# A change to a kernel

A Trainium2 kernel in raw Bass. Each change is traced through the code before it is run; then its result is given, and at the end why.

## The inputs

From the reference program:

~~~python
kernel_name = 'mk_seq_postln_d2_jaxref_r4_4921a9'
~~~

The reference program's inputs, by name, type and shape:

~~~text
L0_attn_x: float32 [8, 512, 256]
L0_attn_conv_w: float32 [3, 256, 4]
L0_attn_conv_b: float32 [3, 256]
L0_attn_wr_w: float32 [3, 256, 256]
L0_attn_wr_b: float32 [3, 256]
L0_attn_wi_w: float32 [3, 256, 256]
L0_attn_wi_b: float32 [3, 256]
L0_attn_log_a: float32 [3, 256]
L0_attn_wo_w: float32 [3, 256, 256]
L0_attn_norm_w: float32 [3, 256]
L0_attn_norm_out_w: float32 [256]
L0_ffn_Wg: float32 [256, 8]
L0_ffn_W1: float32 [8, 256, 512]
L0_ffn_W2: float32 [8, 512, 256]
L1_attn_Wq: float32 [256, 256]
L1_attn_Wk: float32 [256, 256]
L1_attn_Wv: float32 [256, 256]
L1_attn_rel_table: float32 [511, 16]
L1_attn_gamma: float32 [256]
L1_attn_beta: float32 [256]
L1_ffn_router_w: float32 [256, 16]
L1_ffn_router_b: float32 [16]
L1_ffn_w1: float32 [16, 256, 512]
L1_ffn_b1: float32 [16, 512]
L1_ffn_w2: float32 [16, 512, 256]
L1_ffn_b2: float32 [16, 256]
~~~

## The kernel

This version passes the check below. Parts that the changes do not touch are left out, as marked.

~~~python
from contextlib import ExitStack
import numpy as np
import concourse.bass as bass
from concourse import mybir
F32 = mybir.dt.float32
F32R = mybir.dt.float32r
I32 = mybir.dt.int32
ALU = mybir.AluOpType
ACT = mybir.ActivationFunctionType
AX = mybir.AxisListType
P = 128
B, S, D = 8, 512, 256
T = B * S
TILES = T // P
DC = D // P
BANK = 512
# ... lines 17 to 23 left out
class Stage:
    before = None
    def __init__(self, nc, ctx, tag):
        self.nc, self.ctx, self.tag, self.sems = nc, ctx, tag, []
        self.old, Stage.before = Stage.before, self
        self.held = ExitStack()
        ctx.callback(self.close)
    def close(self):
        if self.old is not None:
            self.old.held.close()
    def clear_old(self, pool):
        if self.old is not None:
            for sem in self.old.sems:
                pool.sem_clear(sem)
    def sb(self, name, shape, dt=F32):
        return self.ctx.enter_context(self.nc.sbuf_tensor(f"{self.tag}_{name}", shape, dt))
    def ps(self, name, shape=(P, BANK), dt=F32):
        return self.ctx.enter_context(self.nc.psum_tensor(f"{self.tag}_{name}", list(shape), dt))
    def sem(self, name):
        sem = self.held.enter_context(self.nc.semaphore(f"{self.tag}_{name}"))
        self.sems.append(sem)
        return sem
    def dge_sem(self, name):
        return self.nc.alloc_semaphore(f"{self.tag}_{name}")
class Chain:
    def __init__(self, eng, sem):
        self.eng, self.sem, self.n = eng, sem, 0
# ... lines 51 to 57 left out
PAD = 4
XCS = 3
def recurrent_layers(nc, xT, gate_w, cols, h_out):
    with ExitStack() as ctx:
        st = Stage(nc, ctx, "rec")
        H = st.sb("H", [P, DC, B, PAD + S])
# ... lines 64 to 76 left out
        M = st.sb("M", [P, DC, GB, S + 1])
# ... lines 78 to 108 left out
        s_out = st.sem("stored")
        block = ctx.enter_context(nc.Block())
        xv = xT.rearrange("(c p) (b s) -> p c b s", p=P, s=S)
        def where(u):
            return u // PAIRS, u % PAIRS
        @block.sync
        def _(sp):
            for g in range(PAIRS):
                for c in range(DC):
                    sp.dma_start(H[:, c, GB * g:GB * (g + 1), PAD:], xv[:, c, GB * g:GB * (g + 1)]).then_inc(s_x[g], 16)
                if g == 0:
                    sp.dma_start(CV[:].rearrange("p l c k -> p (l c k)"), cols).then_inc(s_cv, 16)
                if g < LAYERS:
                    for m in range(3):
                        sp.dma_start(W[:, g, m], gate_w[g, m].rearrange("(c p) o -> p c o", p=P)).then_inc(s_w[g], 16)
            hv = h_out.rearrange("(c p) (b s) -> p c b s", p=P, s=S)
            for g in range(PAIRS):
                sp.wait_ge(s_norm, DC * GB * ((LAYERS - 1) * PAIRS + g + 1))
                for c in range(DC):
                    sp.dma_start(hv[:, c, GB * g:GB * (g + 1)], H[:, c, GB * g:GB * (g + 1), PAD:]).then_inc(s_out, 16)
            sp.wait_ge(s_out, 16 * DC * PAIRS)
        @block.gpsimd
        def _(pool):
            nc.gpsimd.memset(H[:, :, :, 0:PAD], 0.0).then_inc(s_const, 1)
            nc.gpsimd.memset(M[:, :, :, 0:1], 0.0).then_inc(s_const, 1)
            nc.gpsimd.memset(floor[:], LOG_FLOOR).then_inc(s_const, 1)
            nc.gpsimd.memset(mean_w[:], 1.0 / D).then_inc(s_const, 1)
            nc.gpsimd.memset(eps[:], RMS_EPS).then_inc(s_const, 1)
# ... lines 137 to 281 left out
        def _(dve):
# ... lines 283 to 298 left out
            def decay(u):
# ... lines 300 to 311 left out
                nc.vector.tensor_tensor(RT[u % 2][:], M[:, :, :, 1:], M[:, :, :, 0:S], ALU.subtract).then_inc(s_d, 1)
# ... lines 313 to 356 left out
QT = 4
GROUPS = TILES // QT
T_LAG = 3
def join(nc, tag, x, ys, out, ident, *, yT=None, rms_w=None, affine=None, outT=None, router=None, logits=None, bufs=GROUPS,
         background=()):
    N = bufs
    with ExitStack() as ctx:
        st = Stage(nc, ctx, tag)
        X = [st.sb(f"X{k}", [P, QT, D]) for k in range(N)]
        Y = [st.sb(f"Y{k}", [P, QT, D]) for k in range(N)]
# ... lines 367 to 385 left out
        if router is not None:
            E = router.shape[1]
# ... lines 388 to 407 left out
        s_st = [st.sem(f"z_stored{k}") for k in range(N)]
# ... lines 409 to 412 left out
        block = ctx.enter_context(nc.Block())
        def tokens(a, q):
            return a.rearrange("(j p) d -> p j d", p=P)[:, QT * q:QT * (q + 1), :]
# ... lines 416 to 418 left out
        def _(sp):
            def load(q):
# ... lines 421 to 424 left out
                if q >= N:
                    sp.wait_ge(s_st[q % N], 16 * (q // N))
                    if transposed:
                        sp.wait_ge(s_zt, DC * (q - N + 1))
                sp.dma_start(X[q % N][:], tokens(x, q)).then_inc(s_x[q % N], 16)
                if ys is not None:
                    for dst, y in zip((Y, Y2)[0:len(ys)] if len(ys) > 1 else (Y,), ys):
                        sp.dma_start(dst[q % N][:], tokens(y, q)).then_inc(s_x[q % N], 16)
# ... lines 433 to 446 left out
            for q in range(GROUPS):
# ... lines 448 to 450 left out
                sp.dma_start(tokens(out, q), Y[q % N][:]).then_inc(s_st[q % N], 16)
# ... lines 452 to 454 left out
            for k in range(N):
                sp.wait_ge(s_st[k], 16 * GROUPS // N)
# ... lines 457 to 460 left out
        def _(pool):
            for k, value in enumerate((LN_EPS, RMS_EPS, affine[0] if affine is not None else LN_EPS)):
                nc.gpsimd.memset(eps[:, k:k + 1], value).then_inc(s_eps, 1)
            for dst, src, loaded in background:
                pool.dma_start(dst, src).then_inc(loaded, 16)
            st.clear_old(pool)
            if affine is not None:
                pool.wait_ge(s_w, 16 * weights)
                for q in range(GROUPS):
                    pool.wait_ge(s_x[q % N], loads * (q // N + 1))
                    nc.gpsimd.tensor_tensor(X[q % N][:], X[q % N][:], WB[:, 1:2].to_broadcast([P, QT, D]), ALU.add).then_inc(s_xb, 1)
            if ys is not None and len(ys) > 1:
                for q in range(GROUPS):
                    pool.wait_ge(s_x[q % N], loads * (q // N + 1))
                    nc.gpsimd.tensor_tensor(Y[q % N][:], Y[q % N][:], Y2[q % N][:], ALU.add).then_inc(s_y2, 1)
        @block.tensor
        def _(pe):
            def y_transposes(q):
                pe.wait_ge(s_yt_in[q % 2], 16 * (q // 2 + 1))
                for pair in range(QT // 2):
# ... lines 481 to 483 left out
                    for t in range(2):
                        j = 2 * pair + t
                        for c in range(DC):
                            at = t * D + c * P
# ... lines 488 to 497 left out
            def logit_products(q):
                pe.wait_ge(s_zc, DC * (q + 1))
                for j in range(QT):
                    for c in range(DC):
                        at = (QT * q + j) * E
# ... lines 503 to 515 left out
        def _(act):
# ... lines 517 to 519 left out
            def inverse_root(dst, src, bias, scale, done):
                own.after(nc.scalar.activation(dst, src, ACT.Ln, bias=bias, scale=scale))
                nc.scalar.activation(dst, dst, ACT.Exp, scale=-0.5).then_inc(done, 1)
# ... lines 523 to 541 left out
            def copies(q):
# ... lines 543 to 546 left out
                for c in range(DC):
                    act.wait_ge(s_zt, DC * q + c + 1)
                    nc.scalar.copy(ZT[q % 2][:, c], z_ps[c][:, 0:QT * P]).then_inc(s_zc, 1)
# ... lines 550 to 557 left out
        def _(dve):
            own = Chain(dve, s_dve)
            def moments(src, stat, out, q, done):
                for j in range(QT):
                    own.n += 1
                    nc.vector.bn_stats(stat[:, q % N, j], src[:, j]).then_inc(s_dve, 1)
# ... lines 564 to 577 left out
            def add(q):
# ... lines 579 to 584 left out
                if rms_w is not None:
                    dve.wait_ge(s_rstd1, q + 1)
                    if q >= N:
                        dve.wait_ge(s_st[k], 16 * (q // N))
# ... lines 589 to 624 left out
            if router is not None:
                dve.wait_ge(s_lg, GROUPS)
                nc.vector.tensor_copy(logits[:].rearrange("p j e -> p (j e)"), L_ps[:, 0:TILES * E]).then_inc(s_dve, 1)
def identity(nc, ident, s_zero):
    with nc.Block() as block:
        @block.gpsimd
        def _(pool):
            nc.gpsimd.memset(ident[:], 0.0).then_inc(s_zero, 1)
            pool.wait_ge(s_zero, 1)
            nc.gpsimd.affine_select(out=ident[:], in_=ident[:], compare_op=ALU.not_equal, fill=1.0, base=0,
                                    pattern=[[-1, P]], channel_multiplier=1)
F16 = mybir.dt.float16
SAME = 16
SLOTS_AT_ONCE = 4
# ... lines 639 to 644 left out
        def _(pool):
            nc.gpsimd.iota(C["iota"][:], [[1, C["iota"].shape[1]]], base=0, channel_multiplier=0,
                           allow_small_or_imprecise_dtypes=True)
            nc.gpsimd.iota(C["token"][:], [[P, TILES]], base=1, channel_multiplier=1, allow_small_or_imprecise_dtypes=True)
            nc.gpsimd.memset(C["ones"][:], 1.0).then_inc(s, 1)
            nc.gpsimd.memset(C["below"][:], 1.0).then_inc(s, 1)
            pool.wait_ge(s, 2)
            nc.gpsimd.affine_select(out=C["below"][:], in_=C["below"][:], compare_op=ALU.is_gt, fill=0.0, base=0,
                                    pattern=[[1, P]], channel_multiplier=-1)
            nc.gpsimd.iota(C["iota16"][:], [[1, C["iota16"].shape[1]]], base=0, channel_multiplier=0,
                           allow_small_or_imprecise_dtypes=True)
            nc.gpsimd.memset(C["same"][:], 1.0).then_inc(s, 1)
            pool.wait_ge(s, 3)
            nc.gpsimd.affine_select(out=C["same"][:], in_=C["same"][:], compare_op=ALU.is_ge, fill=0.0, base=0,
                                    pattern=[[-SAME, P // SAME], [0, SAME]], channel_multiplier=1).then_inc(s, 1)
            pool.wait_ge(s, 4)
            nc.gpsimd.affine_select(out=C["same"][:], in_=C["same"][:], compare_op=ALU.is_ge, fill=0.0, base=SAME - 1,
                                    pattern=[[SAME, P // SAME], [0, SAME]], channel_multiplier=-1)
BITS = 30
def route(nc, tag, E, K, C, logits, bias, comb_out, TOK, TE, background=(), zeroed=()):
    NT = slot_tiles(E, K)
    CAP = T // E
    with ExitStack() as ctx:
        st = Stage(nc, ctx, tag)
        big = [P, E, TILES]
        PR = st.sb("PR", big)
        V = st.sb("V", big)
# ... lines 672 to 678 left out
        LB = st.sb("LB", [P, TILES, E])
# ... lines 680 to 712 left out
        end = st.sb("end", [E, 1])
# ... lines 714 to 720 left out
        if K == 1:
            t_ps = [st.ps(f"t_ps{k}", (P, 2 * P)) for k in range(2)]
# ... lines 723 to 731 left out
        s_set = st.sem("patterns_set")
# ... lines 733 to 748 left out
        s_st = st.sem("weights_stored")
        s_dve = st.sem("dve_chain")
        block = ctx.enter_context(nc.Block())
# ... lines 752 to 756 left out
        def _(sp):
            if bias is not None:
                sp.dma_start(BI[:], bias.partition_broadcast(P)).then_inc(s_b, 16)
            if zeroed:
                sp.wait_ge(s_zeros, 1)
            for out in zeroed:
                for j in range(0, TILES, QT):
                    sp.dma_start(out[j * P:(j + QT) * P, :].rearrange("(j p) d -> p j d", p=P), zeros[:]).then_inc(s_clear, 16)
            sp.wait_ge(s_comb, 1)
            sp.dma_start(comb_out.rearrange("(j p) e -> p j e", p=P), CB[:]).then_inc(s_st, 16)
            sp.wait_ge(s_st, 16)
            if zeroed:
                sp.wait_ge(s_clear, 16 * TILES // QT * len(zeroed))
        @block.gpsimd
        def _(pool):
            if zeroed:
                nc.gpsimd.memset(zeros[:], 0.0).then_inc(s_zeros, 1)
            nc.gpsimd.memset(KEEP[:], 1.0).then_inc(s_set, 1)
            nc.gpsimd.iota(WE[:, :, 0], [[-1, E]], base=E, channel_multiplier=0, allow_small_or_imprecise_dtypes=True).then_inc(s_set, 1)
            nc.gpsimd.memset(onesE[:], 1.0).then_inc(s_set, 1)
            pool.wait_ge(s_set, 1)
            nc.gpsimd.memset(KEEP[:, :, 0:1], 0.0).then_inc(s_set, 1)
            for dst, src, loaded in background:
                pool.dma_start(dst, src).then_inc(loaded, 16)
            st.clear_old(pool)
        @block.scalar
        def _(act):
            act.wait_ge(s_sub, 1)
            nc.scalar.activation(LB[:], LB[:], ACT.Exp).then_inc(s_exp, 1)
            if K > 1:
                for g in range(TURNS):
                    act.wait_ge(s_loh, g + 1)
                    if g >= 2:
                        act.wait_ge(s_free, g - 1)
                    nc.scalar.activation(LTV[g % 2][:], LOH[g % 2][:], ACT.Identity, scale=TV[:, g:g + 1]).then_inc(s_ltv, 1)
        @block.tensor
        def _(pe):
# ... lines 794 to 798 left out
            def ranks(mask):
# ... lines 800 to 802 left out
                nc.tensor.matmul(tot_ps[:, 0:E * TILES], C["ones"][:], flat(mask), start=True, stop=True).then_inc(s_count, 1)
# ... lines 804 to 806 left out
                    mm = nc.tensor.transpose(t_ps[0][:, h * P:(h + 1) * P], PRH[:, h].rearrange("p e j -> p (e j)"), C["ident"][:])
# ... lines 808 to 815 left out
                        mm = nc.tensor.transpose(t_ps[k][:, h * P:(h + 1) * P], mask[:, h * P:(h + 1) * P], C["ident"][:])
# ... lines 817 to 830 left out
        def _(dve):
# ... lines 832 to 850 left out
            dve.wait_ge(s_set, 4)
# ... lines 852 to 854 left out
            if bias is not None:
                dve.wait_ge(s_b, 16)
                after(v.tensor_tensor(LB[:], logits[:], BI[:].unsqueeze(1).to_broadcast([P, TILES, E]), ALU.add))
                src = LB
            else:
                src = logits
            after(v.tensor_reduce(m1[:], src[:], AX.X, ALU.max))
            v.tensor_tensor(LB[:], src[:], m1[:].unsqueeze(2).to_broadcast([P, TILES, E]), ALU.subtract).then_inc(s_sub, 1)
# ... lines 863 to 866 left out
            if K == 1:
# ... lines 868 to 887 left out
                split = lambda t: t[:].rearrange("p e (h j) -> p e h j", h=2)
# ... lines 889 to 905 left out
            else:
# ... lines 907 to 917 left out
                v.tensor_tensor(CB[:], CB[:], m2[:].unsqueeze(2).to_broadcast([P, TILES, E]), ALU.mult).then_inc(s_comb, 1)
# ... lines 919 to 934 left out
            after(v.tensor_tensor(own_end[:], cumt[0:E], C["ident"][0:E, 0:E], ALU.mult))
            after(v.tensor_reduce(end[:], own_end[:], AX.X, ALU.add))
            v.tensor_scalar(past[:], C["iota"][0:E, 0:NT], end[:], None, ALU.is_ge).then_inc(s_past, 1)
            for g in range(TURNS):
                if g >= 2:
                    dve.wait_ge(s_free, g - 1)
                at = slice(g * SLOTS_AT_ONCE, (g + 1) * SLOTS_AT_ONCE)
# ... lines 942 to 945 left out
                if K == 1:
                    after(ins)
                    v.tensor_tensor(LTV[g % 2][:], LOH[g % 2][:], TV[:, at].unsqueeze(2).to_broadcast(low), ALU.mult).then_inc(s_ltv, 1)
# ... lines 949 to 966 left out
def experts(nc, tag, E, K, xe, TOK, TE, W1, W2, w_loaded, ident, outs, biases=None):
    NT = slot_tiles(E, K)
    R = 2 * SLOTS_AT_ONCE
    with ExitStack() as ctx:
        st = Stage(nc, ctx, tag)
# ... lines 972 to 975 left out
        Y = [st.sb(f"Y{r}", [P, D]) for r in range(R)]
# ... lines 977 to 997 left out
        block = ctx.enter_context(nc.Block())
        @block.sync
        def _(sp):
            if biases is not None:
                sp.dma_start(B1[:], biases[0].rearrange("e f -> (e f)").partition_broadcast(P)).then_inc(s_bias, 16)
                sp.dma_start(B2[:], biases[1].rearrange("e f -> (e f)").partition_broadcast(P)).then_inc(s_bias, 16)
# ... lines 1004 to 1037 left out
        def _(pe):
# ... lines 1039 to 1053 left out
            def hidden_transposes(n, r):
                pe.wait_ge(s_h, n + 1)
                wait(pe, s_ht, n - 1)
                for f in range(FC):
                    mm = nc.tensor.transpose(ht_ps[r % 2][:, f * P:(f + 1) * P], HB[r % 2][:, f * P:(f + 1) * P], ident[:])
# ... lines 1059 to 1089 left out
        def _(act):
            act.preload_act_table_set("gelu_and_others")
            def x_copy(n, r):
                act.wait_ge(s_xt_mm, n + 1)
                wait(act, s_h_mm, n - 1)
                nc.scalar.copy(XT[r % 2][:].rearrange("p c t -> p (c t)"), xt_ps[r % 2][:]).then_inc(s_xt, 1)
# ... lines 1096 to 1103 left out
            def gate(n, r, g):
                e = act.value_load(TE[0:1, bass.ds(n, 1)], min_val=0, max_val=E - 1)
                if biases is None:
                    act.wait_ge(s_y_mm, n + 1)
                    wait(act, s_sc[r], g * 16)
                    src = y_ps[r % 2]
                else:
                    act.wait_ge(s_yb, n + 1)
                    src = Y[r]
                nc.scalar.activation(Y[r][:], src[:], ACT.Copy, scale=XG[r][:, bass.ds(e + D, 1)]).then_inc(s_y, 1)
# ... lines 1114 to 1158 left out
            lap(0)
            with dve.Fori(1, NT // R - 1) as g:
                lap(g)
            lap(NT // R - 1, last=True)
H = 16
DH = D // H
KC = S // P
SCALE = float(D) ** -0.5
HG = 4
# ... lines 1168 to 1174 stand in the diff
        X = [st.sb(f"X{k}", [P, DC, S]) for k in range(2)]
        HI = [st.sb(f"HI{k}", [P, 2, DC, S], F32R) for k in range(2)]
        LO = [st.sb(f"LO{k}", [P, 2, DC, S], F32R) for k in range(2)]
        qk_ps = [st.ps(f"qk_ps{k}") for k in range(4)]
        v_ps = [st.ps(f"v_ps{k}") for k in range(2)]
        s_w = st.sem("weights_loaded")
        s_x = [st.sem(f"x_loaded{k}") for k in range(2)]
        s_qk = st.sem("qk_product")
        s_hi = st.sem("high_ready")
        s_lo = st.sem("low_ready")
        s_vmm = st.sem("v_product")
        s_v = st.sem("v_ready")
        s_st = [st.sem(f"qk_stored{k}") for k in range(2)]
        block = ctx.enter_context(nc.Block())
        NP = 2 * DC
        @block.sync
# ... lines 1191 to 1196 stand in the diff
                    for m in range(2):
                        dst = qk[m, part].rearrange("(c p) t -> p c t", p=P)[:, :, b * S:(b + 1) * S]
                        sp.dma_start(dst, tile[b % 2][:, m].bitcast(F32)).then_inc(s_st[b % 2], 16)
            for b in range(B):
                if b >= 2:
                    sp.wait_ge(s_qk, NP * (b - 1))
                    sp.wait_ge(s_vmm, 2 * (b - 1))
                sp.dma_start(X[b % 2][:], xT.rearrange("(c p) t -> p c t", p=P)[:, :, b * S:(b + 1) * S]).then_inc(s_x[b % 2], 16)
                if b >= 1:
                    store(b - 1)
            store(B - 1)
            for k in range(2):
                sp.wait_ge(s_st[k], 64 * B // 2)
        @block.gpsimd
        def _(pool):
            nc.gpsimd.memset(V[:, :, :, DH:VW], 1.0)
            st.clear_old(pool)
        @block.tensor
        def _(pe):
            pe.wait_ge(s_w, 48)
            for b in range(B):
# ... lines 1218 to 1228 left out
                for half in range(2):
                    if b >= 1:
                        pe.wait_ge(s_v, 2 * (b - 1) + half + 1)
                    for j in range(2):
                        at = (2 * half + j) * P
                        for c in range(DC):
                            mm = nc.tensor.matmul(v_ps[half][:, j * D:(j + 1) * D], X[b % 2][:, c, at:at + P], W[:, 2, c],
# ... lines 1236 to 1238 left out
        def _(act):
            for b in range(B):
                if b >= 2:
                    act.wait_ge(s_st[b % 2], 64 * (b // 2))
                for n in range(NP):
                    act.wait_ge(s_qk, NP * b + n + 1)
                    nc.scalar.copy(HI[b % 2][:, n // DC, n % DC], qk_ps[n][:]).then_inc(s_hi, 1)
                for half in range(2):
                    act.wait_ge(s_vmm, 2 * b + half + 1)
                    tile = b * KC + 2 * half
                    nc.scalar.copy(V[:, tile:tile + 2, :, 0:DH],
                                   v_ps[half][:].rearrange("p (j h d) -> p j h d", j=2, h=H)).then_inc(s_v, 1)
        @block.vector
        def _(dve):
            for b in range(B):
                if b >= 2:
                    dve.wait_ge(s_st[b % 2], 64 * (b // 2))
                for n in range(NP):
# ... lines 1257 to 1337 stand in the diff
        K = [st.sb(f"K{k}", [P, 2, S], F32R) for k in range(STACKS)]
        MX = [st.sb(f"MX{k}", [P, KC, 2, 2]) for k in range(2)]
        MS = [st.sb(f"MS{k}", [P, KC, 2, 2, 2], F32R) for k in range(2)]
        MH = [st.sb(f"MH{k}", [2 * HG, S], F32R) for k in range(2)]
        PT = [st.sb(f"PT{k}", [P, HG, KC, S]) for k in range(2)]
# ... lines 1343 to 1349 stand in the diff
        x_ps = st.ps("x_ps")
# ... lines 1351 to 1357 stand in the diff
        s_mt = st.sem("maxima_transposed")
        s_mh = st.sem("maxima_copied")
        s_mr = [st.dge_sem(f"maxima_stacked{k}") for k in range(STACKS)]
        s_stm = st.sem("scores_T")
        s_p = st.sem("weights_ready")
        s_pv = st.sem("group_summed")
        s_ot = st.sem("sums_copied")
        s_otr = st.sem("sums_transposed")
        s_tmp = st.sem("group_scaled")
        s_o = st.sem("group_out")
        s_dve = st.sem("dve_chain")
        s_st = [st.dge_sem(f"stored{k}") for k in range(2)]
        block = ctx.enter_context(nc.Block())
        LOADS = 12 * 16
        PER = H // HG
        PIECES = 2 * KC
        def where(n):
            return n // PER, n % PER
        def load(eng, n):
            b, g = where(n)
            k = n % STACKS
            if n >= STACKS:
                eng.wait_ge(s_stm, 4 * KC * (n - STACKS + 1))
            def rows(m, part, half):
                c0 = (g * HG + 2 * half) * DH
                return qk[m, part, c0:c0 + 2 * DH, b * S:(b + 1) * S].rearrange("(h d) s -> d h s", d=DH)
            for half in range(2):
                for i, (pq, pk) in enumerate(((0, 0), (1, 0), (0, 1))):
                    at = half * HALF + i * DH
                    eng.dma_start(Q[k][at:at + DH].bitcast(F32), rows(0, pq, half)).then_inc(s_ld[k], 16)
# ... lines 1388 to 1404 stand in the diff
                for half in range(2):
                    at = half * HALF + 32
                    nc.gpsimd.memset(K[k][at:at + 32].bitcast(F32), -1.0).then_inc(s_set[k], 1)
            def stack_maxima(n):
                k = n % STACKS
                pool.wait_ge(s_mh, n + 1)
                for half in range(2):
                    at = half * HALF + ROW_M
                    pool.dma_start(Q[k][at:at + 2].bitcast(F32), MH[n % 2][half * HG:(half + 1) * HG].bitcast(F32)).then_inc(s_mr[k], 16)
# ... lines 1414 to 1426 stand in the diff
                if n >= 3:
                    add(n - 3)
            st.clear_old(pool)
            for k in range(2):
                pool.wait_ge(s_st[k], 16 * B // 2)
        @block.tensor
        def _(pe):
            def scores(i, qc, half):
                n, p = i // 2, i % 2
                k = n % STACKS
                m = i * KC + qc
                if half == 1:
                    if p == 0 and qc == 0:
                        pe.wait_ge(s_ld[k], LOADS * (n // STACKS + 1))
                    if m >= 2:
                        pe.wait_ge(s_mx, m - 1)
                at = slice(half * HALF, half * HALF + ROW_M)
                mm = nc.tensor.matmul(s_ps[m % 2][:, half], Q[k][at, p, qc * P:(qc + 1) * P], K[k][at, p],
                                      start=True, stop=True)
                if half == 0:
                    mm.then_inc(s_smm, 1)
            def maxima(n):
                pe.wait_ge(s_ms, n + 1)
                if n >= 1:
                    pe.wait_ge(s_mh, n)
                if n >= 4:
                    pe.wait_ge(s_tmp, n - 3)
                for qc in range(KC):
                    mm = nc.tensor.transpose(x_ps[0:2 * HG, qc * P:(qc + 1) * P],
                                             MS[n % 2][:, qc].rearrange("p a b c -> p (a b c)").bitcast(F32), ident[:])
                mm.then_inc(s_mt, 1)
            def scores_T(i, kc, half):
                n, p = i // 2, i % 2
                k = n % STACKS
                if p == 0 and kc == 0 and half == 0:
                    pe.wait_ge(s_mr[k], 32 * (n // STACKS + 1))
                m = 2 * (i * KC + kc) + half
                if m >= 2:
                    pe.wait_ge(s_p, m - 1)
                at = slice(half * HALF, half * HALF + ROW_M + 2)
                nc.tensor.matmul(st_ps[half][:], K[k][at, p, kc * P:(kc + 1) * P], Q[k][at, p],
                                 start=True, stop=True).then_inc(s_stm, 1)
# ... lines 1469 to 1474 stand in the diff
                        pe.wait_ge(s_ot, n)
                for h in range(HG):
                    mm = nc.tensor.matmul(o_ps[32 * h:32 * h + VW, q], V[:, b * KC + kc, g * HG + h], PT[n % 2][:, h, kc, q],
                                          start=(piece == 0), stop=(piece == PIECES - 1))
                if piece == PIECES - 1:
                    mm.then_inc(s_pv, 1)
            def sums_T(n):
                pe.wait_ge(s_ot, n + 1)
                pe.wait_ge(s_mh, min(n + 4, NGROUPS))
                if n >= NGROUPS - 3:
                    pe.wait_ge(s_tmp, n)
# ... lines 1486 to 1498 stand in the diff
                    at = KC * p + slot
                    scores_T(i, slot, 0)
                    if i + LEAD < TWO:
                        scores(i + LEAD, slot, 1)
                    if i + LEAD < TWO:
                        scores(i + LEAD, slot, 0)
                    scores_T(i, slot, 1)
                    if at >= 1 and n >= 1:
                        sums(n - 1, at - 1)
                    if at == PIECES - 1 and n >= 1:
                        sums(n - 1, at)
                    if p == 0 and slot == 1 and n + 1 < NGROUPS:
                        maxima(n + 1)
                    if p == 0 and slot == 3 and n >= 2:
                        sums_T(n - 2)
            for piece in range(PIECES):
                sums(NGROUPS - 1, piece)
                if piece == 1:
# ... lines 1517 to 1519 left out
        def _(act):
            def copy_maxima(n):
                act.wait_ge(s_mt, n + 1)
                if n >= 2:
                    act.wait_ge(s_mr[(n - 2) % STACKS], 32 * ((n - 2) // STACKS + 1))
                nc.scalar.copy(MH[n % 2][:], x_ps[0:2 * HG]).then_inc(s_mh, 1)
            def copy_sums(n):
                act.wait_ge(s_pv, n + 1)
# ... lines 1528 to 1534 stand in the diff
                    act.wait_ge(s_pv, n - 1)
                for kc in range(KC):
                    for half in range(2):
                        act.wait_ge(s_stm, 2 * (i * KC + kc) + half + 1)
                        nc.scalar.activation(PT[n % 2][:, 2 * half + p, kc], st_ps[half][:], ACT.Exp, scale=SCALE).then_inc(s_p, 1)
                    if p == 0 and kc == 0 and n >= 2:
                        copy_sums(n - 2)
                    if p == 0 and kc == 1 and n + 1 < NGROUPS:
                        copy_maxima(n + 1)
# ... lines 1544 to 1546 left out
        def _(dve):
            own = Chain(dve, s_dve)
            def maximum(i, qc):
                n, p = i // 2, i % 2
                if p == 0 and qc == 0 and n >= 2:
                    dve.wait_ge(s_ms, n - 1)
                m = i * KC + qc
                dve.wait_ge(s_smm, m + 1)
                nc.vector.tensor_reduce(MX[n % 2][:, qc, :, p], s_ps[m % 2][:], AX.X, ALU.max).then_inc(s_mx, 1)
            def split(n):
                dve.wait_ge(s_mx, 2 * KC * (n + 1))
                if n >= 2:
                    dve.wait_ge(s_mt, n - 1)
                own.after(nc.vector.tensor_copy(MS[n % 2][:, :, :, 0], MX[n % 2][:]))
                nc.vector.tensor_tensor(MS[n % 2][:, :, :, 1], MX[n % 2][:], MS[n % 2][:, :, :, 0].bitcast(F32),
                                        ALU.subtract).then_inc(s_ms, 1)
            def scale(n):
                dve.wait_ge(s_otr, n + 1)
                if n >= 2:
                    dve.wait_ge(s_o, n - 1)
                x = x_ps[:].rearrange("p (k h w) -> p k h w", k=KC, h=HG)
                own.after(nc.vector.reciprocal(RC[n % 2][:], x[:, :, :, DH:VW]))
                nc.vector.tensor_tensor(TMP[n % 2][:], x[:, :, :, 0:DH], RC[n % 2][:].to_broadcast([P, KC, HG, DH]),
                                        ALU.mult).then_inc(s_tmp, 1)
            for k in range(2):
# ... lines 1572 to 1584 stand in the diff
                    if i + LEAD < TWO:
                        maximum(i + LEAD, slot)
                    if p == 1 and slot == 0 and n >= 2:
                        scale(n - 2)
                if p == 1 and i + LEAD < TWO:
                    split((i + LEAD) // 2)
            scale(NGROUPS - 2)
            scale(NGROUPS - 1)
def expert_loads(W1, W2, w1, w2, E, loaded):
    loads = []
    for e in range(E):
        if W1 is not None:
            loads.append((W1[:, e * W_EXPERT:(e + 1) * W_EXPERT].rearrange("p (c f) -> p c f", c=DC),
                          w1[e].rearrange("(c p) f -> p c f", p=P), loaded))
        if W2 is not None:
            loads.append((W2[:, e * W_EXPERT:(e + 1) * W_EXPERT].rearrange("p (c f) -> p c f", c=FC),
                          w2[e].rearrange("(c p) f -> p c f", p=P), loaded))
    return loads
def two_layers(nc, xT, x, gate_w, cols, norm_out_w, wg0, w1_0, w2_0, wq, wk, wv, rel, gamma, beta,
               router_w, router_b, w1_1, b1, w2_1, b2, out):
    E0, E1, K1 = w1_0.shape[0], w1_1.shape[0], 4
    def dram(name, shape):
        return nc.dram_tensor(name, shape, F32).ap()
    hT = dram("recurrent_T", (D, T))
    x1 = dram("x1", (T, D + E0))
    moe0 = dram("moe0", (T, D))
# ... lines 1611 to 1624 stand in the diff
        NT0, NT1 = slot_tiles(E0, 1), slot_tiles(E1, K1)
        ident = sb(ctx, "ident", [P, P])
        C = {"iota": sb(ctx, "iota", [P, max(NT0, NT1)]), "token": sb(ctx, "token", [P, TILES]),
             "ones": sb(ctx, "ones", [P, P]), "below": sb(ctx, "below", [P, P]),
             "same": sb(ctx, "same", [P, P]), "iota16": sb(ctx, "iota16", [P, NT1], F16), "ident": ident}
        TOK = sb(ctx, "TOK", [P, NT1], I32)
        TE = sb(ctx, "TE", [1, NT1], I32)
        identity(nc, ident, s_ident)
        constants(nc, C, s_patterns)
        recurrent_layers(nc, xT, gate_w, cols, hT)
        with ExitStack() as layer:
            W1, W2 = (sb(layer, f"W{k}_0", [P, E0 * W_EXPERT]) for k in (1, 2))
            logits = sb(layer, "logits0", [P, TILES, E0])
            join(nc, "n0", x, None, x1[:, 0:D], ident, yT=hT, rms_w=norm_out_w, router=wg0, logits=logits)
            route(nc, "r0", E0, 1, C, logits, None, x1[:, D:], TOK[:, 0:NT0], TE[:, 0:NT0],
                  expert_loads(W1, W2, w1_0, w2_0, E0, s_w0))
            experts(nc, "f0", E0, 1, x1, TOK, TE, W1, W2, [(s_w0, 32 * E0)], ident, [moe0])
# ... lines 1642 to 1650 stand in the diff
            join(nc, "n2", x2, [att], x3[:, 0:D], ident, affine=(1e-3, gamma, beta), router=router_w, logits=logits,
                 bufs=GROUPS // 2, background=expert_loads(W1, None, w1_1, w2_1, E1, s_w1))
            route(nc, "r1", E1, K1, C, logits, router_b, x3[:, D:], TOK, TE,
                  expert_loads(None, W2, w1_1, w2_1, E1, s_w1), moe1)
        experts(nc, "f1", E1, K1, x3, TOK, TE, W1, W2, [(s_w1, 32 * E1)], ident, moe1, (b1, b2))
    join(nc, "n3", x3[:, 0:D], moe1, out, None)
    whole.close()
def kernel(**inputs):
    import numpy as _np
# ... lines 1660 to 1665 left out
    x = a["L0_attn_x"].reshape(T, D)
# ... lines 1667 to 1669 left out
    cc = _np.arange(P // H)[:, None, None]
    ra = _np.arange(REL_A)[None, :, None] - 8 * (KC - 1)
    rb = _np.arange(REL_B)[None, None, :] - (H - 1)
    position = _np.clip(S // H * rb + cc - ra + S - 1, 0, table.shape[0] - 1)
    rel = table[position].transpose(0, 3, 1, 2).reshape(P, REL_A, REL_B)
    arrays = {
        "xT": x.T, "x": x, "gate_w": gate_w, "cols": cols.reshape(P, -1), "norm_out_w": a["L0_attn_norm_out_w"],
        "wg0": a["L0_ffn_Wg"], "w1_0": a["L0_ffn_W1"], "w2_0": a["L0_ffn_W2"],
        "wq": a["L1_attn_Wq"], "wk": a["L1_attn_Wk"], "wv": a["L1_attn_Wv"], "rel": rel,
# ... lines 1679 to 1688 left out
    args["out"] = nc.dram_tensor("out", (T, D), F32, kind="ExternalOutput").ap()
    two_layers(nc, **args)
    r = _run(nc, [maps], core_ids=[0])
    return r.results[0]["out"].reshape(B, S, D)
~~~

## The check

Each version is built for the chip and then run in the instruction-level simulator with its race detector on. The run must end, and the outputs must be finite and agree with the reference within bounds. A version can fail by a data race, a semaphore race, a deadlock, NaN or inf, wrong values, a read of memory that it has not written, or a refusal by the build. The simulator fills memory that was never written with NaN and refuses most reads of bytes that still belong to an earlier tile.

## Change 1, to the kernel above

~~~diff
--- before.py
+++ after.py
@@ -1168,7 +1168,7 @@
 NGROUPS = B * H // HG
 VW = DH + 1
 REL_A, REL_B = S // H + 8 * (KC - 1), 2 * H - 1
-def projections(nc, xT, wq, wk, wv, qk, V):
+def projections(nc, xT, wq, wk, wv, qk, V, rel, G, table_loaded):
     with ExitStack() as ctx:
         st = Stage(nc, ctx, "prj")
         W = st.sb("W", [P, 3, DC, D])
@@ -1191,6 +1191,7 @@
         def _(sp):
             for m, w in enumerate((wq, wk, wv)):
                 sp.dma_start(W[:, m], w.rearrange("(c p) o -> p c o", p=P)).then_inc(s_w, 16)
+            sp.dma_start(G[:], rel).then_inc(table_loaded, 16)
             def store(b):
                 for part, (tile, ready) in enumerate(((HI, s_hi), (LO, s_lo))):
                     sp.wait_ge(ready, NP * (b + 1))
@@ -1257,81 +1258,16 @@
                     dve.wait_ge(s_hi, NP * b + n + 1)
                     nc.vector.tensor_tensor(LO[b % 2][:, n // DC, n % DC], qk_ps[n][:],
                                             HI[b % 2][:, n // DC, n % DC].bitcast(F32), ALU.subtract).then_inc(s_lo, 1)
-def relative_part(nc, rel, V, ident, out, background=()):
-    with ExitStack() as ctx:
-        st = Stage(nc, ctx, "rel")
-        G = st.sb("G", [P, REL_A, REL_B])
-        VB = st.sb("VB", [P, KC, H, B, DH])
-        O = [st.sb(f"O{k}", [P, S]) for k in range(2)]
-        OUT = st.sb("OUT", [P, TILES, D])
-        o_ps = [st.ps(f"o_ps{k}") for k in range(2)]
-        t_ps = [st.ps(f"t_ps{k}") for k in range(2)]
-        s_g = st.sem("table_loaded")
-        s_vb = st.sem("values_ready")
-        s_mm = st.sem("product")
-        s_o = st.sem("product_copied")
-        s_t = st.sem("transposed")
-        s_c = st.sem("tokens_ready")
-        s_st = st.sem("stored")
-        block = ctx.enter_context(nc.Block())
-        @block.sync
-        def _(sp):
-            sp.dma_start(G[:], rel).then_inc(s_g, 16)
-            for half in range(2):
-                sp.wait_ge(s_c, H // 2 * (half + 1))
-                at = slice(half * D // 2, (half + 1) * D // 2)
-                sp.dma_start(out.rearrange("(j p) d -> p j d", p=P)[:, :, at], OUT[:, :, at]).then_inc(s_st, 16)
-            sp.wait_ge(s_st, 32)
-        @block.gpsimd
-        def _(pool):
-            for dst, src, loaded in background:
-                pool.dma_start(dst, src).then_inc(loaded, 16)
-            st.clear_old(pool)
-        @block.tensor
-        def _(pe):
-            pe.wait_ge(s_g, 16)
-            for h in range(H + 1):
-                if h < H:
-                    if h >= 2:
-                        pe.wait_ge(s_o, h - 1)
-                    for kc in range(KC):
-                        a0, b0 = 8 * (KC - 1 - kc), H - 1 - h
-                        if h == 0:
-                            pe.wait_ge(s_vb, kc + 1)
-                        mm = nc.tensor.matmul(o_ps[h % 2][:], VB[:, kc, h].rearrange("p b d -> p (b d)"),
-                                              G[:, a0:a0 + S // H, b0:b0 + H], start=(kc == 0), stop=(kc == KC - 1))
-                    mm.then_inc(s_mm, 1)
-                if h >= 1:
-                    g = h - 1
-                    pe.wait_ge(s_o, g + 1)
-                    if g >= 2:
-                        pe.wait_ge(s_c, g - 1)
-                    for qc in range(KC):
-                        mm = nc.tensor.transpose(t_ps[g % 2][:, qc * P:(qc + 1) * P], O[g % 2][:, qc * P:(qc + 1) * P], ident[:])
-                    mm.then_inc(s_t, 1)
-        @block.scalar
-        def _(act):
-            for h in range(H):
-                act.wait_ge(s_mm, h + 1)
-                if h >= 2:
-                    act.wait_ge(s_t, h - 1)
-                nc.scalar.copy(O[h % 2][:], o_ps[h % 2][:]).then_inc(s_o, 1)
-        @block.vector
-        def _(dve):
-            v = V[:].rearrange("p (b k) h w -> p k h b w", k=KC)
-            for kc in range(KC):
-                nc.vector.tensor_copy(VB[:, kc], v[:, kc, :, :, 0:DH]).then_inc(s_vb, 1)
-            for h in range(H):
-                dve.wait_ge(s_t, h + 1)
-                nc.vector.tensor_copy(OUT[:, :, h * DH:(h + 1) * DH].rearrange("p (b k) d -> p k b d", k=KC),
-                                      t_ps[h % 2][:].rearrange("p (k b d) -> p k b d", k=KC, b=B)).then_inc(s_c, 1)
 STACKS = 4
 HEADS = B * H
 TWO = HEADS // 2
 LEAD = 4
 HALF = P // 2
 ROW_M = 3 * DH
-def attention(nc, qk, V, ident, rel_out, out):
+LEAD_SLOTS = LEAD * KC
+LEAD_HEADS = [[] if h < 4 else [2 * (h - 4), 2 * (h - 4) + 1] if h < 8 else [h] for h in range(H)]
+MAXIMA_HEAD = 11
+def attention(nc, qk, V, G, table_loaded, ident, out):
     with ExitStack() as ctx:
         st = Stage(nc, ctx, "att")
         Q = [st.sb(f"Q{k}", [P, 2, S], F32R) for k in range(STACKS)]
@@ -1343,7 +1279,8 @@
         OT = [st.sb(f"OT{k}", [P, S]) for k in range(2)]
         RC = [st.sb(f"RC{k}", [P, KC, HG, 1]) for k in range(2)]
         TMP = [st.sb(f"TMP{k}", [P, KC, HG, DH]) for k in range(2)]
-        OUT = [st.sb(f"OUT{k}", [P, KC, D]) for k in range(2)]
+        O = [st.sb(f"O{k}", [P, S]) for k in range(2)]
+        OUT = st.sb("OUT", [P, TILES, D])
         s_ps = [st.ps(f"s_ps{k}", (P, 2, BANK)) for k in range(2)]
         st_ps = [st.ps(f"st_ps{k}") for k in range(2)]
         o_ps = st.ps("o_ps")
@@ -1351,7 +1288,10 @@
         s_set = [st.sem(f"stack_set{k}") for k in range(STACKS)]
         s_banks = st.sem("banks_set")
         s_ld = [st.sem(f"stack_loaded{k}") for k in range(STACKS)]
-        s_rel = [st.sem(f"rel_loaded{k}") for k in range(2)]
+        s_rmm = st.sem("rel_product")
+        s_ro = st.sem("rel_product_copied")
+        s_rt = st.sem("rel_transposed")
+        s_c = st.sem("rel_tokens_ready")
         s_smm = st.sem("scores")
         s_mx = st.sem("maximum_ready")
         s_ms = st.sem("maxima_split")
@@ -1388,17 +1328,13 @@
                     eng.dma_start(K[k][at:at + DH].bitcast(F32), rows(1, pk, half)).then_inc(s_ld[k], 16)
         def tokens(a, b):
             return a.rearrange("(j p) d -> p j d", p=P)[:, KC * b:KC * (b + 1), :]
+        v = V[:, :, :, 0:DH].rearrange("p (b k) h d -> p k h b d", k=KC)
         @block.sync
         def _(sp):
             for n in range(NGROUPS):
                 if n < STACKS:
                     sp.wait_ge(s_set[n], 2)
                 load(sp, n)
-                b, g = where(n)
-                if g == 2:
-                    if b >= 2:
-                        sp.wait_ge(s_st[b % 2], 16 * (b // 2))
-                    sp.dma_start(OUT[b % 2][:], tokens(rel_out, b)).then_inc(s_rel[b % 2], 16)
         @block.gpsimd
         def _(pool):
             for k in range(2, STACKS):
@@ -1414,13 +1350,13 @@
             def add(n):
                 b, g = where(n)
                 pool.wait_ge(s_tmp, n + 1)
-                if g == 0:
-                    pool.wait_ge(s_rel[b % 2], 16 * (b // 2 + 1))
-                o = OUT[b % 2][:, :, g * HG * DH:(g + 1) * HG * DH]
+                if n == 0:
+                    pool.wait_ge(s_c, H)
+                o = OUT[:, KC * b:KC * (b + 1), g * HG * DH:(g + 1) * HG * DH]
                 nc.gpsimd.tensor_tensor(o, o, TMP[n % 2][:].rearrange("p k h d -> p k (h d)"), ALU.add).then_inc(s_o, 1)
                 if g == PER - 1:
                     pool.wait_ge(s_o, n + 1)
-                    pool.dma_start(tokens(out, b), OUT[b % 2][:]).then_inc(s_st[b % 2], 16)
+                    pool.dma_start(tokens(out, b), OUT[:, KC * b:KC * (b + 1)]).then_inc(s_st[b % 2], 16)
             for n in range(NGROUPS + 3):
                 if n < NGROUPS:
                     stack_maxima(n)
@@ -1469,6 +1405,8 @@
             def sums(n, piece):
                 b, g = where(n)
                 kc, q = piece // 2, slice(piece % 2 * (S // 2), (piece % 2 + 1) * (S // 2))
+                if n == 0 and piece == 0:
+                    pe.wait_ge(s_banks, 2)
                 if piece == 0:
                     pe.wait_ge(s_p, 4 * KC * (n + 1))
                     if n >= 1:
@@ -1486,13 +1424,33 @@
                 for qc in range(KC):
                     mm = nc.tensor.transpose(x_ps[:, qc * P:(qc + 1) * P], OT[n % 2][:, qc * P:(qc + 1) * P], ident[:])
                 mm.then_inc(s_otr, 1)
-            pe.wait_ge(s_banks, 2)
-            for i in range(LEAD):
+            def rel_product(h):
+                if h >= 2:
+                    pe.wait_ge(s_ro, h - 1)
+                for kc in range(KC):
+                    a0, b0 = 8 * (KC - 1 - kc), H - 1 - h
+                    mm = nc.tensor.matmul(st_ps[h % 2][:], v[:, kc, h], G[:, a0:a0 + S // H, b0:b0 + H],
+                                          start=(kc == 0), stop=(kc == KC - 1))
+                mm.then_inc(s_rmm, 1)
+            def rel_transposes(h):
+                pe.wait_ge(s_ro, h + 1)
+                if h >= 1:
+                    pe.wait_ge(s_c, h)
                 for qc in range(KC):
+                    mm = nc.tensor.transpose(o_ps[:, qc * P:(qc + 1) * P], O[h % 2][:, qc * P:(qc + 1) * P], ident[:])
+                mm.then_inc(s_rt, 1)
+            pe.wait_ge(table_loaded, 16)
+            for h in range(H):
+                rel_product(h)
+                for m in LEAD_HEADS[h]:
                     for half in (1, 0):
-                        scores(i, qc, half)
-                    if i == 2 and qc == 1:
-                        maxima(0)
+                        scores(m // KC, m % KC, half)
+                if h == MAXIMA_HEAD:
+                    pe.wait_ge(s_banks, 1)
+                    maxima(0)
+                if h >= 1:
+                    rel_transposes(h - 1)
+            rel_transposes(H - 1)
             for i in range(TWO):
                 n, p = i // 2, i % 2
                 for slot in range(KC):
@@ -1528,7 +1486,13 @@
                 if n >= 2:
                     act.wait_ge(s_otr, n - 1)
                 nc.scalar.copy(OT[n % 2][:], o_ps[:]).then_inc(s_ot, 1)
-            copy_maxima(0)
+            for h in range(H):
+                act.wait_ge(s_rmm, h + 1)
+                if h >= 2:
+                    act.wait_ge(s_rt, h - 1)
+                nc.scalar.copy(O[h % 2][:], st_ps[h % 2][:]).then_inc(s_ro, 1)
+                if h == MAXIMA_HEAD:
+                    copy_maxima(0)
             for i in range(TWO):
                 n, p = i // 2, i % 2
                 if p == 0 and n >= 2:
@@ -1572,13 +1536,21 @@
                 for half in range(2):
                     at = half * HALF + 32
                     nc.vector.memset(K[k][at:at + 32].bitcast(F32), -1.0).then_inc(s_set[k], 1)
+            def rel_tokens(h):
+                dve.wait_ge(s_rt, h + 1)
+                nc.vector.tensor_copy(OUT[:, :, h * DH:(h + 1) * DH].rearrange("p (b k) d -> p k b d", k=KC),
+                                      o_ps[:].rearrange("p (k b d) -> p k b d", k=KC, b=B)).then_inc(s_c, 1)
+            nc.vector.memset(x_ps[:], 0.0).then_inc(s_banks, 1)
+            for h in range(H):
+                for m in LEAD_HEADS[h]:
+                    maximum(m // KC, m % KC)
+                    if m % (2 * KC) == 2 * KC - 1:
+                        split(m // (2 * KC))
+                if h >= 1:
+                    rel_tokens(h - 1)
+            rel_tokens(H - 1)
+            dve.wait_ge(s_c, H)
             nc.vector.memset(o_ps[:], 0.0).then_inc(s_banks, 1)
-            nc.vector.memset(x_ps[:], 0.0).then_inc(s_banks, 1)
-            for i in range(LEAD):
-                for qc in range(KC):
-                    maximum(i, qc)
-                if i % 2 == 1:
-                    split(i // 2)
             for i in range(TWO):
                 n, p = i // 2, i % 2
                 for slot in range(KC):
@@ -1611,14 +1583,13 @@
     x2 = dram("x2", (T, D))
     x2T = dram("x2_T", (D, T))
     qk = dram("qk_pairs", (2, 2, D, T))
-    att_rel = dram("attention_bias_part", (T, D))
     att = dram("attention", (T, D))
     x3 = dram("x3", (T, D + E1))
     moe1 = [dram(f"moe1_{k}", (T, D)) for k in range(2)]
     Stage.before = None
     whole = ExitStack()
-    s_ident, s_patterns, s_w0, s_w1 = (whole.enter_context(nc.semaphore(name)) for name in (
-        "ident_zeroed", "patterns_set", "experts0_loaded", "experts1_loaded"))
+    s_ident, s_patterns, s_w0, s_w1, s_table = (whole.enter_context(nc.semaphore(name)) for name in (
+        "ident_zeroed", "patterns_set", "experts0_loaded", "experts1_loaded", "table_loaded"))
     with ExitStack() as ctx:
         def sb(c, name, shape, dt=F32):
             return c.enter_context(nc.sbuf_tensor(name, shape, dt))
@@ -1642,9 +1613,9 @@
         join(nc, "n1", x1[:, 0:D], [moe0], x2, ident, outT=x2T)
         with ExitStack() as layer:
             V = sb(layer, "V", [P, TILES, H, VW])
-            projections(nc, x2T, wq, wk, wv, qk, V)
-            relative_part(nc, rel, V, ident, att_rel)
-            attention(nc, qk, V, ident, att_rel, att)
+            G = sb(layer, "G", [P, REL_A, REL_B])
+            projections(nc, x2T, wq, wk, wv, qk, V, rel, G, s_table)
+            attention(nc, qk, V, G, s_table, ident, att)
         W1, W2 = (sb(ctx, f"W{k}_1", [P, E1 * W_EXPERT]) for k in (1, 2))
         with ExitStack() as layer:
             logits = sb(layer, "logits1", [P, TILES, E1])
~~~

### Trace

1. Hunks in order.
- `projections` gains `rel, G, table_loaded`, and its SP queue issues `sp.dma_start(G[:], rel).then_inc(table_loaded, 16)`.
- `relative_part` is removed: its G, VB, O, OUT, four PSUM banks and seven semaphores.
- New constants are `LEAD_SLOTS`, `LEAD_HEADS` and `MAXIMA_HEAD`.
- `attention` gets O[2] and one OUT `[P, TILES, D]`. `s_rel` gives way to `s_rmm, s_ro, s_rt, s_c`. SP drops the rel_out loads.
- Pool's `add` reads the large OUT.
- PE, ACT and DVE prologues interleave 16 relative heads with 16 score slots over st_ps, o_ps and s_ps. The x_ps memset goes first, and the o_ps memset moves after the heads.
- `two_layers` drops `att_rel`, and adds `s_table` and a layer-level G.

2. Space.
- Q and K take 8 × 4096 = 32768 B. MX, MS, RC and TMP take 128 + 256 + 128 + 2048. MH, OT and O take 4096 each, PT 65536, OUT 32768. The sum is 145920.
- V is 32·16·17·4 = 34816 and G is 56·31·4 = 6944, giving 187680 B. The shared constants are a few KiB of small tiles, and W1/W2 of layer 1 are allocated later.
- The total is well over 5 KiB under the roughly 208 KiB usable.
- PSUM: s_ps 4 banks, st_ps 2, o_ps 1, x_ps 1, which is 8 of 8.

3. Who fills G before the first read? Only the SP DMA writes it, and it is not waited for in `projections`. The one reader is PE, whose prologue begins with `pe.wait_ge(table_loaded, 16)`. One DMA gives exactly 16, and the full count means the data has landed, as the Trainium skill's DMA page states. `table_loaded` is not in any Stage's `sems`, so `clear_old` in attention clears only projection semaphores, whose users all sit in the finished block. Both ends agree.

4. Operands of `rel_product`. `v` views V as p k h b d, so `v[:, kc, h]` is `[128, 8, 16]`: 128 columns, b step 4·16·17 = 1088 elements, d step 1. Partitions come from dim 0, and two free dims fit the start-plus-pairs encoding. Both V and G are F32. The removed code used a compact VB copy, so legality here needs its own basis. The SBUF page allows step/count pairs for an operand, and the Trainium skill states no contiguity need for an fp32 stationary operand; how strict the builder is about three dims is the residual doubt. Column order (b d) matches the old VB. The G slice reaches a0+32 ≤ 56 and b0+16 ≤ 31. V's values were written by ACT in the preceding block.

5. st_ps rotation. PE head h waits `s_ro >= h-1`, meaning the copy of h-2 is done. At h=2, bank 0 needs s_ro 1; at h=15, bank 1 needs 14. Could `scores_T(0, 0, 0)`, with m=0 and no s_p wait, overwrite bank 0 while ACT reads it? PE passed `pe.wait_ge(s_ro, h + 1)` with h=15, so all 16 copies are finished. Both banks are free.

6. O and o_ps. ACT writes O[h%2] after `s_rt >= h-1`, so the transposes of h-2 have completed. PE transposes h after s_ro h+1 and `s_c >= h`, so DVE has read h-1 from o_ps. DVE reads after s_rt h+1. PE and DVE therefore alternate on the bank with no collision. Four transposes share the bank but nothing accumulates.

7. The o_ps memset. DVE waits `s_c >= 16`, which follows its own last read, and that read followed the last transpose. PE enters `sums(0, 0)` only after `s_banks >= 2`. Stale has_written bits from the transposes are cleared per quadrant by `start=(piece == 0)`. Piece 1 writes the other half with start false and finds clear bits, hence overwrites. The added wait and the moved one pair up.

8. x_ps. The memset raises s_banks to 1. PE waits for 1 before `maxima(0)`, and ACT reads after `s_mt`. The later increment comes from the same engine after a wait, so it cannot stand in for the first.

9. Is there a cycle in the prologue? `LEAD_HEADS` gives h=4: 0,1; 5: 2,3; 6: 4,5; 7: 6,7; 8..15: 8..15. That is sixteen slots once each, in order.
- h=0..3: PE product 1, then transposes 0 need s_ro 1. DVE at h=1 runs tokens 0.
- h=4: PE product 4 needs s_ro 3. Scores 0 and 1 need stack 0, whose K rows DVE set before this loop. Transposes 3 need s_c 3, made by DVE in h=3 before maximum(0).
- h=5: score 2 needs s_mx 1 and score 3 needs s_mx 2, both from DVE h=4. Transposes 4 need s_c 4, which DVE gives after maximum(1) once s_rt is 4.
- h=7: DVE runs maxima 6 and 7, then split(0) with s_mx 8.
- h=8: score 8 needs s_mx 7 and stack 1 loaded.

10. Head 11: PE product 11 needs s_ro 10. Score 11 follows, then maxima(0) needs s_banks 1 and s_ms 1, both past. ACT copies product 11 (s_rt 10, given by transposes 9 at PE h=10), then waits s_mt 1, which PE gives without needing ACT's head 11. Transposes 10 need s_ro 11, already there. No cycle arises.

11. The end: DVE h=15 runs maximum 15, split(1) (15 % 8 = 7, s_mx 16) and tokens 14. PE transposes 15 need s_c 15, then DVE tokens 15, s_c 16, memset. The main loop asks `scores(4, 0)` for s_mx 15, already met, and `maxima(1)` for s_ms 2 and s_mh 1. `scores_T(0)` needs s_mr[0], fed by Pool after s_mh 1. Score slots through m=15 are all issued, so the LEAD handover is intact.

12. s_ps banks: slot m waits `s_mx >= m-1`, so the read of m-2 has ended. s_smm rises on half 0, issued second, as matmuls complete in order. The reduction sees both halves.

13. OUT. DVE fills all token columns for heads 0..15; Pool's first add waits `s_c >= H`, and later adds follow on Pool's queue. Slice `KC*b : KC*(b+1)` matches `tokens(out, b)`. The store waits s_o n+1, so it sees completed adds. No slot is reused, so dropping the SP wait on s_st leaves no WAR. Each s_st gets 4·16 = 64, and Pool waits `16 * B // 2` = 64 before OUT is released. The s_rel waits and increments vanish together, and `att_rel` has no reader left.

14. Values: the transposed q chunk qc lands at token index (b, qc), and o_ps splits as (k b d), equal to the removed code's layout. The pool then adds TMP once per group.

15. Weighing: no fault found. The riskiest new access is PE's reuse of st_ps and o_ps for the relative product before the score traffic; `pe.wait_ge(s_ro, h + 1)` at h=15 and `pe.wait_ge(s_banks, 2)` close it. A lesser doubt is the three-dim stationary view at build. The forecast is that the version passes.

Verdict before the run: it passes the check (chance of passing: 88 in 100).

### Result

The version was refused by the build.

~~~text
AssertionError: matmul: the stationary operand (lhsT) lowers to [[8704, 128], [1088, 8], [1, 16]], which must be a [K, M] pattern with exactly one free dimension (got 3 dims including the partition dim); slice or rearrange lhsT so its free dims merge (the compiler back end: "RHS AP can only have one free dimension")
  line 1618, in two_layers: attention(nc, qk, V, G, s_table, ident, att)
  line 1368, in attention: @block.tensor
  line 1444, in _: rel_product(h)
  line 1432, in rel_product: mm = nc.tensor.matmul(st_ps[h % 2][:], v[:, kc, h], G[:, a0:a0 + S // H, b0:b0 + H],
~~~

## Trying a fix

The message rejects the stationary operand `v[:, kc, h]` of `rel_product`: 128 partitions at row pitch 8704, then two free dims, `[1088, 8]` and `[1, 16]`. Step 4 of the trace named this view as its residual doubt. This repair lays the 128 columns adjacent, so that they merge into one free dimension; a separate 32768 B copy would make 220448 B, too much, so it borrows the still idle `PT[1]`.

~~~diff
--- before.py
+++ after.py
@@ -1289,4 +1289,5 @@
         s_banks = st.sem("banks_set")
         s_ld = [st.sem(f"stack_loaded{k}") for k in range(STACKS)]
+        s_vb = st.sem("values_ready")
         s_rmm = st.sem("rel_product")
         s_ro = st.sem("rel_product_copied")
@@ -1330,4 +1331,5 @@
             return a.rearrange("(j p) d -> p j d", p=P)[:, KC * b:KC * (b + 1), :]
         v = V[:, :, :, 0:DH].rearrange("p (b k) h d -> p k h b d", k=KC)
+        vb = PT[1][:].rearrange("p a k s -> p a (k s)").rearrange("p a (h b d) -> p a h b d", h=H, b=B)
         @block.sync
         def _(sp):
@@ -1430,5 +1432,7 @@
                 for kc in range(KC):
                     a0, b0 = 8 * (KC - 1 - kc), H - 1 - h
-                    mm = nc.tensor.matmul(st_ps[h % 2][:], v[:, kc, h], G[:, a0:a0 + S // H, b0:b0 + H],
+                    if h == 0:
+                        pe.wait_ge(s_vb, kc + 1)
+                    mm = nc.tensor.matmul(st_ps[h % 2][:], vb[:, kc, h].rearrange("p b d -> p (b d)"), G[:, a0:a0 + S // H, b0:b0 + H],
                                           start=(kc == 0), stop=(kc == KC - 1))
                 mm.then_inc(s_rmm, 1)
@@ -1541,4 +1545,6 @@
                 nc.vector.tensor_copy(OUT[:, :, h * DH:(h + 1) * DH].rearrange("p (b k) d -> p k b d", k=KC),
                                       o_ps[:].rearrange("p (k b d) -> p k b d", k=KC, b=B)).then_inc(s_c, 1)
+            for kc in range(KC):
+                nc.vector.tensor_copy(vb[:, kc], v[:, kc]).then_inc(s_vb, 1)
             nc.vector.memset(x_ps[:], 0.0).then_inc(s_banks, 1)
             for h in range(H):
~~~

Each `vb[:, kc, h]` merges to one free dim of 128. The 4·16·8·16 values fill `PT[1]`'s 8192 elements exactly, so the total stays 187680 B plus constants. PE waits for each of the four copies; ACT writes `PT` only after `s_rmm` reaches 16, when every product has read them. DVE waits on nothing before copying, so no cycle arises. The risks are the chained view and a fault the build had hidden in the prologue. Chance of passing: 87 in 100.

The patched version passed the check.

The run confirms that the build accepts the merged operand and that the check, race detector included, finds no fault in borrowing `PT[1]`; the patched version was not run on a chip. The patch cures the fault. It gives up the change's saving of the copies: DVE makes four of them before its prologue, and PE's first head waits for them. The large `OUT` and the interleaved prologue stay.

## Why change 1 failed

The rule comes from the message: outside DoubleRow, a matmul's stationary operand must lower to a `[K, M]` pattern with exactly one free dimension. The two free dims here, of 8 and 16, merge only if the outer step equals the inner step times the inner count, 1·16 = 16. Before the change the tile `VB` met this, since its `(b d)` columns lay next to each other. The moving operand `G` may keep two free dims, and passed with them.

On a chip. The build refuses this version, so no program exists and nothing reaches a chip.

The trace in hindsight. Step 4 went wrong in its weighing. It derived the exact shape and the b step of 1088, then allowed it because "two free dims fit the start-plus-pairs encoding". That applies the general operand format of the SBUF page to a matmul's weights. It named the doubt about the builder, which step 15 repeats as "lesser", yet the forecast stayed a pass.

The printed diff held the clue: the removed block spent a whole tile, `VB`, and four `tensor_copy` instructions on regrouping V. It then merged with `VB[:, kc, h].rearrange("p b d -> p (b d)")`, while `G` went in unmerged. The change drops both the copy and the merge on the stationary side only.

Steps 5 to 13 argue about the order of a program that the build had refused. The patched version keeps that order apart from the added copies and their waits, and it passed.

To carry over. When a change gives a matmul (outside DoubleRow) a new view as lhsT, for instance because it removes a compacting copy, write out the view's step and count pairs and check that the free dims merge into one (outer step = inner step × inner count).
